# A change to a kernel

A Trainium2 kernel in raw Bass. Each change is traced through the code before it is run; then its result is given, and at the end why.

## The inputs

From the reference program:

~~~python
kernel_name = 'mk_conv_preact_d2_conv_nchw192_665ca9'
~~~

The reference program's inputs, by name, type and shape:

~~~text
x: float32 [16, 192, 32, 32]
L0_conv_ln_w: float32 [192]
L0_conv_ln_b: float32 [192]
L0_conv_w_up: float32 [192, 768]
L0_conv_b_up: float32 [768]
L0_conv_conv_k: float32 [384, 4]
L0_conv_conv_b: float32 [384]
L0_conv_w_q: float32 [384, 384]
L0_conv_w_k: float32 [384, 384]
L0_conv_w_i: float32 [1152, 12]
L0_conv_b_i: float32 [12]
L0_conv_w_f: float32 [1152, 12]
L0_conv_b_f: float32 [12]
L0_conv_skip: float32 [384]
L0_conv_mh_w: float32 [384]
L0_conv_mh_b: float32 [384]
L0_conv_w_down: float32 [384, 192]
L0_conv_b_down: float32 [192]
L0_conv_w_lin: float32 [192, 192]
L0_conv_b_lin: float32 [192]
L0_conv_conv2_w: float32 [192, 192, 3, 3]
L0_conv_conv2_b: float32 [192]
L0_conv_bn_g: float32 [192]
L0_conv_bn_b: float32 [192]
L1_conv_norm1_w: float32 [192]
L1_conv_norm1_b: float32 [192]
L1_conv_in_proj_w: float32 [902, 192]
L1_conv_conv_w: float32 [512, 4]
L1_conv_conv_b: float32 [512]
L1_conv_dt_bias: float32 [6]
L1_conv_A_log: float32 [6]
L1_conv_D_skip: float32 [6]
L1_conv_ssm_norm_w: float32 [384]
L1_conv_out_proj_w: float32 [192, 384]
L1_conv_norm2_w: float32 [192]
L1_conv_norm2_b: float32 [192]
L1_conv_ffn_w1: float32 [384, 192]
L1_conv_ffn_b1: float32 [384]
L1_conv_ffn_w2: float32 [192, 384]
L1_conv_ffn_b2: float32 [192]
~~~

## The kernel

This version passes the check below. Parts that the changes do not touch are left out, as marked.

~~~python
from contextlib import ExitStack
import concourse.bass as bass
from concourse import mybir
F32 = mybir.dt.float32
BF16 = mybir.dt.bfloat16
ALU = mybir.AluOpType
ACT = mybir.ActivationFunctionType
AX = mybir.AxisListType.X
B, C, HW = 16, 192, 32
T = HW * HW
CH = C // 2
INNER = 2 * C
G3 = INNER // 128
NT = T // 512
L = 128
NCH = T // L
# ... lines 17 to 34 left out
    at, out = 0, {}
# ... lines 36 to 44 left out
    def __init__(self, sem, per_image, unit=1):
        self.sem, self.per_image, self.unit = sem, per_image, unit
    def at(self, image, count):
        return (image * self.per_image + count) * self.unit
def later(image):
    return not (isinstance(image, int) and image == 0)
class Own:
    def __init__(self, sem):
        self.sem, self.count, self.per_image, self.image, self.before = sem, 0, 0, 0, 0
# ... lines 54 to 61 left out
    def step(self):
        self.count += 1
        return 1
    def value(self):
        return self.before + self.image * self.per_image + self.count
def over_images(eng, own, body, after=None, first=2):
# ... lines 68 to 79 left out
def layer0(nc, ctx, d, shared):
    def sb(name, shape, dt=F32):
        return ctx.enter_context(nc.sbuf_tensor(name, shape, dt))
    def signal(name, per_image, unit=1):
        return Signal(ctx.enter_context(nc.semaphore(name)), per_image, unit)
    bank = shared["bank"]
# ... lines 86 to 90 left out
    Wup = sb("Wup", [CH, 2, 2 * INNER])
    Wq = sb("Wq", [128, G3, INNER])
    Wk = sb("Wk", [128, G3, INNER])
# ... lines 94 to 101 left out
    arena = sb("arena", [128, NCH * NH0 * V0 + 2 * (NCH // 2) * INNER])
    w_num, w_dd = NCH * NH0 * V0, NCH // 2 * INNER
# ... lines 104 to 112 left out
    WT = arena[:, ATS["b_sel0"][1]:ATS["b_sel0"][1] + 2 * G3 * INNER].rearrange("p (c n) -> p c n", c=2 * G3)
# ... lines 114 to 122 left out
    KT = sb("KT", [128, 2, INNER])
# ... lines 124 to 207 left out
    own_v = Own(ctx.enter_context(nc.semaphore("vector_own")))
# ... lines 209 to 216 left out
    in_half = lambda k: slice(NORM[k][0] % 4 * INNER, (NORM[k][1] - NORM[k][0] // 4 * 4) * INNER)
# ... lines 218 to 249 left out
    def _(pool):
# ... lines 251 to 260 left out
        def body(i):
# ... lines 262 to 264 left out
            nc.gpsimd.tensor_tensor(X2[:, :, :], X2[:, :, :], XG[:, :, :], ALU.add).then_inc(rx_ready.sem, 1)
# ... lines 266 to 270 left out
            for c in range(NCH):
                for g in range(G3):
# ... lines 273 to 281 left out
                    if 2 <= j < 2 + G3:
                        nc.gpsimd.tensor_scalar(XA[:, j - 2, :], XA[:, j - 2, :], w128("skip", j - 2), w128("mh_b", j - 2),
                                                ALU.mult, ALU.add).then_inc(u_ready.sem, 1)
# ... lines 285 to 519 left out
    def _(act):
        A = nc.scalar.activation
# ... lines 522 to 532 left out
        def body(i, rest=True):
# ... lines 534 to 546 left out
            act.wait_ge(own_a.sem, own_a.value())
            for n in range(NT):
                A(RS[:, span(n)], RS[:, span(n)], ACT.Exp, scale=-0.5).then_inc(rs_ready.sem, 1)
            if has_conv:
                conv_out(i - 1, 1)
            for n in range(NT):
                act.wait_ge(hn_ready.sem, hn_ready.at(i, n + 1))
                for c in range(2):
                    A(H[:, c, span(n)], H[:, c, span(n)], ACT.Identity,
                      bias=w96("ln_b", c), scale=w96("ln_w", c)).then_inc(h_ready.sem, 1)
# ... lines 557 to 578 left out
            for c in range(NCH):
                act.wait_ge(vt_mm.sem, vt_mm.at(i, c + 1))
                A(heads(VE[:, c, :], V0)[:, :, 0:DH0], heads(bank[4 + c % 2][:, 0:INNER], DH0), ACT.Copy).then_inc(vt_evac.sem, 1)
# ... lines 582 to 589 left out
            act.wait_ge(own_a.sem, own_a.value())
            A(R[:, 2, :], R[:, 0, :], ACT.Abs).then_inc(own_a.sem, own_a.step())
            act.wait_ge(own_a.sem, own_a.value())
            A(R[:, 2, :], R[:, 2, :], ACT.Exp, scale=-1.0).then_inc(own_a.sem, own_a.step())
            act.wait_ge(own_a.sem, own_a.value())
            A(R[:, 2, :], R[:, 2, :], ACT.Ln, bias=1.0).then_inc(row_i.sem, 1)
            def queries(w):
                act.wait_ge(qk_mm.sem, qk_mm.at(i, w + 1))
                A(Q[:, w // 2, span(w % 2)], bank[w % 4][:, :], ACT.Copy).then_inc(q_evac.sem, 1)
            for w in range(4):
                queries(w)
            for part in range(3):
# ... lines 602 to 606 left out
                A(AB3[p, :, :], AB[p, :, :], ACT.Copy).then_inc(part_cast.sem, 1)
# ... lines 608 to 612 left out
            def keys(c):
# ... lines 614 to 616 left out
                A(KT[:, c % 2, :], bank[7][:, 0:INNER], ACT.Copy).then_inc(kt_evac.sem, 1)
# ... lines 618 to 644 left out
    def _(dve):
        V = nc.vector
# ... lines 647 to 658 left out
        def body(i, rest=True):
# ... lines 660 to 668 left out
            dve.wait_ge(own_v.sem, own_v.value())
# ... lines 670 to 674 left out
            dve.wait_ge(own_v.sem, own_v.value())
            V.tensor_tensor(gs[:, :, 2], gs[:, :, 0], gs[:, :, 6], ALU.subtract).then_inc(own_v.sem, own_v.step())
            dve.wait_ge(own_v.sem, own_v.value())
            V.tensor_tensor(gs[:, :, 2], gs[:, :, 2], gs[:, :, 2], ALU.mult).then_inc(gn_dev.sem, 1)
            dve.wait_ge(gn_var.sem, gn_var.at(i, 1))
            V.scalar_tensor_tensor(gs[:, :, 3], bank[6][0:CH, 8:10], GN_EPS, gs[:, :, 7],
                                   ALU.add, ALU.add).then_inc(gn_sum.sem, 1)
# ... lines 682 to 704 left out
            dve.wait_ge(own_v.sem, own_v.value())
            if later(i):
                dve.wait_ge(hT_evac.sem, hT_evac.at(i - 1, 6))
            for g in range(G3):
# ... lines 709 to 712 left out
                V.tensor_scalar(XA[:, g, :], XIN[:, g, 0:T], w128("conv_k", 4 * g), w128("conv_b", g),
                                ALU.mult, ALU.add).then_inc(own_v.sem, own_v.step())
                for t in range(1, TAPS):
                    dve.wait_ge(own_v.sem, own_v.value())
                    ins = V.scalar_tensor_tensor(
                        XA[:, g, :], XIN[:, g, t:t + T], w128("conv_k", 4 * g + t), XA[:, g, :], ALU.mult, ALU.add)
# ... lines 719 to 725 left out
            dve.wait_ge(own_v.sem, own_v.value())
            V.tensor_tensor_scan(R[:, 2, :], reset, R[:, 3, :], 0.0, ALU.mult, ALU.add).then_inc(own_v.sem, own_v.step())
            V.memset(MX[:, 0:1], 0.0).then_inc(own_v.sem, own_v.step())
            V.tensor_tensor_scan(MX[:, 1:1 + T], R[:, 3, :], R[:, 1, :], 0.0, ALU.add, ALU.max).then_inc(own_v.sem, own_v.step())
            dve.wait_ge(own_v.sem, own_v.value())
# ... lines 731 to 735 left out
            V.tensor_tensor(by_chunk(R[:, 0, :]), by_chunk(AB[0:12, 1, :]), spread(MX[:, 0:T:L]), ALU.add).then_inc(own_v.sem, own_v.step())
            V.tensor_tensor(by_chunk(R[:, 3, :]), by_chunk(AB[0:12, 0, :]),
                            spread(AB[0:12, 1, L - 1::L]), ALU.add).then_inc(row_gx.sem, 1)
# ... lines 739 to 756 left out
            def state(c):
# ... lines 758 to 768 left out
                for g in range(G3):
                    o = slice(g * HG * V0, (g + 1) * HG * V0)
                    ins = V.scalar_tensor_tensor(ST[:, o], ST[:, o], DEC[:, g, c:c + 1], TC[:, o], ALU.mult, ALU.add)
# ... lines 772 to 779 left out
            def total(c):
# ... lines 781 to 784 left out
                else:
                    dve.wait_ge(inter_used.sem, inter_used.at(i, c))
                    V.tensor_tensor(out, bank[6][:, 0:NH0 * V0], TI[:, :], ALU.add).then_inc(num_done.sem, 1)
# ... lines 788 to 793 left out
            def center(k):
# ... lines 795 to 798 left out
                dve.wait_ge(own_v.sem, own_v.value())
# ... lines 800 to 802 left out
                V.scalar_tensor_tensor(dd, sm[:, 1, at].unsqueeze(2).broadcast_to([128, n, DH0]),
                                       -1.0 / DH0, num[:, :, 0:DH0], ALU.mult, ALU.add).then_inc(dd_ready.sem, 1)
            def spread_of(k):
# ... lines 806 to 808 left out
                dve.wait_ge(own_v.sem, own_v.value())
                V.scalar_tensor_tensor(sm[:, 2, at], sm[:, 1, at], 1.0 / DH0, sm[:, 0, at],
                                       ALU.mult, ALU.add).then_inc(arg_ready.sem, 1)
            def normalise(k):
                dve.wait_ge(rho_ready.sem, rho_ready.at(i, k + 1))
                at, n, num, dd, _ = views(k)
                V.tensor_tensor(dd, dd, sm[:, 3, at].unsqueeze(2).broadcast_to([128, n, DH0]),
                                ALU.mult).then_inc(hn_tok.sem, 1)
            def gate(half):
                dve.wait_ge(u_ready.sem, u_ready.at(i, 3))
                for g in range(G3):
# ... lines 820 to 822 left out
                    V.scalar_tensor_tensor(TZ[:, :], bank[hT_bank[half * G3 + g]][:, :], w128("mh_w", g),
                                           XA[:, g, span(half)], ALU.mult, ALU.add).then_inc(hT_evac.sem, 1)
# ... lines 825 to 827 left out
            for c in range(NCH):
# ... lines 829 to 845 left out
                if 2 <= c <= 5:
                    normalise(c - 2)
# ... lines 848 to 851 left out
            normalise(4)
            spread_of(5)
            normalise(5)
# ... lines 855 to 860 left out
            for w in range(4):
                m, n = w // 2, w % 2
                dve.wait_ge(down_mm.sem, down_mm.at(i, w + 1))
                V.scalar_tensor_tensor(
                    YP[:, m, 1 + 16 * n:17 + 16 * n, 1:1 + HW], bank[w][0:CH, :].rearrange("p (r s) -> p r s", s=HW),
                    w96("b_down", m), X2[:, m, span(n)].rearrange("p (r s) -> p r s", s=HW), ALU.add, ALU.add).then_inc(y_done.sem, 1)
        over_images(dve, own_v, body, lambda i: body(i, rest=False))
def layer1(nc, ctx, d, shared, out):
    def sb(name, shape, dt=F32):
        return ctx.enter_context(nc.sbuf_tensor(name, shape, dt))
    def signal(name, per_image, unit=1):
        return Signal(ctx.enter_context(nc.semaphore(name)), per_image, unit)
    bank = shared["bank"]
# ... lines 874 to 876 left out
    KX = INNER + NS
    Win = sb("Win", [CH, 2, 2 * INNER + 2 * NS + NH1])
    Wout = sb("Wout", [128, G3, C])
    Wf1 = sb("Wf1", [CH, 2, INNER])
# ... lines 881 to 901 left out
    ZT = sb("ZT", [128, NCH, INNER])
    XT = sb("XT", [128, NCH, KX])
    XD = sb("XD", [128, 2, INNER])
    XW = sb("XW", [128, 2, INNER])
# ... lines 906 to 914 left out
    ST = sb("m_ST", [NS, INNER])
    TI = sb("m_TI", [128, INNER])
    YT = sb("YT", [128, NCH, INNER])
    JK = sb("JK", [128, INNER])
    SS = sb("SS", [128, NCH])
    RR = sb("RR", [128, NCH])
# ... lines 921 to 927 left out
    yt = YT[:, :, :].rearrange("p c n -> p (c n)")
# ... lines 929 to 935 left out
    setup = signal("m_setup", 0)
    n_setup = 11
    y_loaded = signal("y_loaded", 1, 16)
    x_loaded = signal("m_x_loaded", 1, 16)
    y_scaled = signal("y_scaled", 2)
    y_leaky = signal("y_leaky", 1)
    x1_ready = signal("x1_ready", 1)
    gn_stats = signal("m_gn_stats", 1)
    gn_mean = signal("m_gn_mean", 1)
    gn_dev = signal("m_gn_dev", 1)
    gn_var = signal("m_gn_var", 1)
    gn_sum = signal("m_gn_sum", 1)
    gn_rstd = signal("m_gn_rstd", 1)
    xg_ready = signal("m_xg_ready", 2)
    ln2 = {n: signal(f"ln2_{n}", c) for n, c in
           [("mean", 2), ("d", 2), ("sq", 2), ("var", 2), ("ln", 2), ("rs", 2), ("hn", 2), ("h", 4)]}
    ht_mm = signal("ht_mm", 4)
    ht_evac = signal("ht_evac", 4)
    hv_ready = signal("hv_ready", 1)
    hr_ready = signal("hr_ready", 1)
    ht_ready = signal("ht_ready", NCH)
    u_stored = signal("u_stored", 2, 16)
    u_loaded = signal("u_loaded", 1, 16)
    in_mm = signal("in_mm", 18)
    in_evac = signal("in_evac", 18)
    conv_done = signal("m_conv_done", XBC_T)
    xs_ready = signal("xs_ready", 5)
    row_sp = signal("row_sp", 1)
    cu_ready = signal("cu_ready", 1)
    part_cast = signal("m_part_cast", 3)
    part_left = signal("m_part_left", 2)
    row_w = signal("row_w", 1)
    row_we = signal("row_we", 1)
    g_ready = signal("g_ready", 2)
    w_ready = signal("w_ready", 1)
    dg_ready = signal("dg_ready", 1)
    gw_mm = signal("m_gw_mm", 2)
    gt_ready = signal("m_gt_ready", 2)
    xt_mm = signal("xt_mm", NCH)
    xt_evac = signal("xt_evac", NCH)
    xd_ready = signal("xd_ready", NCH)
    xw_ready = signal("xw_ready", NCH)
    xu_ready = signal("xu_ready", NCH)
    s_mm = signal("s_mm", NCH)
    e_mm = signal("e_mm", 2 * NCH)
    x_exp = signal("m_x_exp", 2 * NCH)
    p_ready = signal("m_p_ready", 2 * NCH)
    state_mm = signal("m_state_mm", NCH - 1)
    st_ready = signal("m_st_ready", NCH - 1)
    o_mm = signal("m_o_mm", NCH)
# ... lines 986 to 992 stand in the diff
    rr_ready = signal("rr_ready", NCH)
    yn_ready = signal("yn_ready", NCH)
    gT_mm = signal("gT_mm", NCH)
    gT_evac = signal("gT_evac", NCH)
    out_mm = signal("out_mm", 4)
    xf_ready = signal("xf_ready", 4)
    xf_copied = signal("xf_copied", 2)
    xs_added = signal("xs_added", 1)
    xx_ready = signal("xx_ready", 4)
    xx_moved = signal("xx_moved", 1)
    f1_mm = signal("f1_mm", 6)
    f1_evac = signal("f1_evac", 6)
    f2_mm = signal("f2_mm", 4)
    out_ready = signal("out_ready", 4)
    stored = signal("stored", 1, 16)
    own_v = Own(ctx.enter_context(nc.semaphore("m_vector_own")))
    own_f = Own(ctx.enter_context(nc.semaphore("m_vector_front_own")))
    own_a = Own(ctx.enter_context(nc.semaphore("m_scalar_own")))
    block_ctx = ctx.enter_context(nc.Block())
    x_in = d["x"].rearrange("b (c p) h w -> b p c (h w)", p=CH)
    x_out = out.rearrange("b (c p) h w -> b p c (h w)", p=CH)
    u_by_token = d["u"].rearrange("b (g c p n) -> b g p c n", g=2, p=128, n=C)
    u_by_channel = d["u"].rearrange("b (c p t) -> b p c t", c=2, t=T)
    y_in = d["yc"].rearrange("b p (c t) -> b p c t", c=2)
    span = lambda n: slice(n * 512, (n + 1) * 512)
    chunk = lambda c: slice(c * L, (c + 1) * L)
    heads = lambda ap: ap.rearrange("p (h v) -> p h v", v=DH1)
    has_main = lambda k: not (isinstance(k, int) and k < 1)
    has_back = lambda k: not (isinstance(k, int) and k < 2)
    in_order = (8, 9, 6, 7, 0, 1, 2, 3, 4, 5) + tuple(range(10, 18))
    in_bank = tuple(n % 4 for n in range(10)) + (4, 5, 2, 3, 0, 1, 4, 5)
    def tile_rows(w):
        return (slice(INNER + (w // 2) * 128, INNER + (w // 2 + 1) * 128) if w < 8
                else slice(2 * INNER + 2 * NS, 2 * INNER + 2 * NS + NH1))
    @block_ctx.sync
    def _(sp):
        loads = [
            (Win[:, :, :], d["w_in"].rearrange("(c p) n -> p c n", p=CH)),
            (Wout[:, :, :], d["w_out"].rearrange("(c p) n -> p c n", p=128)),
            (Wf1[:, :, :], d["w_f1"].rearrange("(c p) n -> p c n", p=CH)),
            (Wf2[:, :, :], d["w_f2"].rearrange("(c p) n -> p c n", p=128)),
            (n1[:, :, :], d["norm1"].rearrange("p (k n) -> p k n", k=2)),
            (sel[:, :], d["select"][0:96, ATS["a_sel1"][0]:ATS["b_sel1"][1]]),
        ]
        for dst, src in loads:
            sp.dma_start(dst, src).then_inc(loaded.sem, 16)
        assert len(loads) == 6
        def store(i):
            sp.wait_ge(out_ready.sem, out_ready.at(i, 4))
            sp.dma_start(x_out[i], OUT[:, :, :]).then_inc(stored.sem, 16)
# ... lines 1043 to 1047 left out
                if later(k):
                    sp.wait_ge(conv_done.sem, conv_done.at(k - 1, XBC_T))
                sp.dma_start(XL, x_in[k]).then_inc(x_loaded.sem, 16)
            if has_back(k):
                store(k - 2)
            if front:
                for g in range(2):
                    sp.wait_ge(ht_ready.sem, ht_ready.at(k, NCH // 2 * (g + 1)))
                    sp.dma_start(u_by_token[k][g], HT[:, g, :, :]).then_inc(u_stored.sem, 16)
                sp.wait_ge(u_stored.sem, u_stored.at(k, 2))
                if later(k):
                    sp.wait_ge(in_mm.sem, in_mm.at(k - 1, 18))
                sp.dma_start(U[:, :, :], u_by_channel[k]).then_inc(u_loaded.sem, 16)
        over_images(sp, None, body, lambda k: body(k, False), first=3)
        store(B - 1)
        sp.wait_ge(stored.sem, stored.at(B - 1, 1))
    @block_ctx.gpsimd
    def _(pool):
        pool.memset(CU3[:, :], 0.0).then_inc(setup.sem, 1)
        pool.memset(GWD[:, :], 0.0).then_inc(setup.sem, 1)
        pool.memset(XBC[:, :, 0:PAD], 0.0).then_inc(setup.sem, 1)
        pool.memset(ones[:, :], 1.0).then_inc(setup.sem, 1)
        rsqrt = lambda o, x: nc.gpsimd.tensor_tensor(
            o, x, eps[0:x.shape[0], 1:2].broadcast_to(list(x.shape)), ALU.pow)
        ffn_bias = shared["w96_pair"]("ffn_b2").unsqueeze(2).broadcast_to([CH, 2, T])
        pool.wait_ge(setup.sem, n_setup - 2)
        rsqrt(bns[:, :, 3], bns[:, :, 2]).then_inc(setup.sem, 1)
        pool.wait_ge(setup.sem, n_setup)
        def body(k, front=True):
            i = k - 1
            if has_back(k):
                pool.wait_ge(ln2["var"].sem, ln2["var"].at(k - 2, 2))
                pool.wait_ge(xx_ready.sem, xx_ready.at(k - 2, 4))
                nc.gpsimd.tensor_tensor(OUT[:, :, :], XX[:, :, :], ffn_bias, ALU.add).then_inc(xx_moved.sem, 1)
            if has_main(k):
                if has_back(k):
                    pool.wait_ge(xx_moved.sem, xx_moved.at(k - 2, 1))
                pool.wait_ge(xg_ready.sem, xg_ready.at(i, 2))
                nc.gpsimd.tensor_tensor(XX[:, :, :], X1[:, :, :], XG[:, :, :], ALU.add).then_inc(xs_added.sem, 1)
            if front:
                if has_main(k):
                    pool.wait_ge(xs_added.sem, xs_added.at(i, 1))
                pool.wait_ge(y_leaky.sem, y_leaky.at(k, 1))
                pool.wait_ge(x_loaded.sem, x_loaded.at(k, 1))
                nc.gpsimd.tensor_tensor(X1[:, :, :], Y0[:, :, :], XL, ALU.add).then_inc(x1_ready.sem, 1)
                pool.wait_ge(gn_sum.sem, gn_sum.at(k, 1))
                rsqrt(gs[:, :, 5], gs[:, :, 3]).then_inc(gn_rstd.sem, 1)
            if not has_main(k):
                pool.wait_ge(hv_ready.sem, hv_ready.at(k, 1))
                rsqrt(hmv[:, :, 3], hmv[:, :, 2]).then_inc(hr_ready.sem, 1)
                return
            def reciprocal(c):
                pool.wait_ge(ms_ready.sem, ms_ready.at(i, c + 1))
                rsqrt(RR[:, c:c + 1], SS[:, c:c + 1]).then_inc(rr_ready.sem, 1)
            for c in range(NCH):
                pool.wait_ge(xt_evac.sem, xt_evac.at(i, c + 1))
                if c == 0:
                    pool.wait_ge(gt_ready.sem, gt_ready.at(i, 1))
                x = heads(XT[:, c, 0:INNER])
                by_head = lambda ap: ap.unsqueeze(2).broadcast_to([128, NH1, DH1])
                if c >= 2:
                    pool.wait_ge(o_mm.sem, o_mm.at(i, c - 1))
                    pool.wait_ge(state_mm.sem, state_mm.at(i, c - 1))
                nc.gpsimd.tensor_tensor(heads(XD[:, c % 2, :]), x, by_head(GT[:, c, 12:18]), ALU.mult).then_inc(xd_ready.sem, 1)
                nc.gpsimd.tensor_tensor(heads(XW[:, c % 2, :]), x, by_head(GT[:, c, 6:12]), ALU.mult).then_inc(xw_ready.sem, 1)
# ... lines 1113 to 1122 stand in the diff
                if c == 6 and front:
                    pool.wait_ge(hv_ready.sem, hv_ready.at(k, 1))
                    rsqrt(hmv[:, :, 3], hmv[:, :, 2]).then_inc(hr_ready.sem, 1)
            reciprocal(NCH - 2)
            reciprocal(NCH - 1)
        over_images(pool, None, body, lambda k: body(k, False), first=3)
        pool.wait_ge(ln2["var"].sem, ln2["var"].at(B - 1, 2))
        pool.wait_ge(xx_ready.sem, xx_ready.at(B - 1, 4))
        nc.gpsimd.tensor_tensor(OUT[:, :, :], XX[:, :, :], ffn_bias, ALU.add).then_inc(xx_moved.sem, 1)
    @block_ctx.tensor
    def _(pe):
        mm = nc.tensor.matmul
        pe.wait_ge(loaded.sem, 6 * 16)
        pe.wait_ge(setup.sem, n_setup)
        def average(i, kind, src, ready, count):
            b = 4 if kind == "mean" else 6
            for n in range(NT):
                pe.wait_ge(ready.sem, ready.at(i, count if kind == "mean" else n + 1))
                for c in range(2):
                    last = mm(bank[b + n][0:CH, :], mean_w[0:CH, :], src[:, c, span(n)], start=(c == 0), stop=(c == 1))
                last.then_inc(ln2[kind].sem, 1)
        def ffn1(p, taken):
            pe.wait_ge(ln2["h"].sem, ln2["h"].at(p, 4))
            for w in range(6):
                m, n = w // 2, w % 2
                if taken and w < 4:
                    pe.wait_ge(in_evac.sem, in_evac.at(p + 1, taken - 5 + w))
                if w >= 4:
                    pe.wait_ge(f1_evac.sem, f1_evac.at(p, w - 3))
                for c in range(2):
                    last = mm(bank[(taken + w) % 4][:, :], Wf1[:, c, m * 128:(m + 1) * 128], H2[:, c, span(n)],
                              start=(c == 0), stop=(c == 1))
                last.then_inc(f1_mm.sem, 1)
        def ffn2(p, part, taken):
            pe.wait_ge(f1_evac.sem, f1_evac.at(p, 6))
            for w in (2 * part, 2 * part + 1):
                m, n = w // 2, w % 2
                for c in range(G3):
                    last = mm(bank[(taken + 6 + w) % 4][0:CH, :], Wf2[:, c, m * CH:(m + 1) * CH], F[:, c, span(n)],
                              start=(c == 0), stop=(c == 2))
                last.then_inc(f2_mm.sem, 1)
        def group_mean(k):
            pe.wait_ge(gn_stats.sem, gn_stats.at(k, 1))
            if has_main(k):
                pe.wait_ge(in_evac.sem, in_evac.at(k - 1, 18))
            mm(bank[5][0:CH, 0:4], group[0:CH, :], gs[:, :, 0:2], start=True, stop=True).then_inc(gn_mean.sem, 1)
        def group_spread(k):
            pe.wait_ge(gn_dev.sem, gn_dev.at(k, 1))
            mm(bank[5][0:CH, 8:10], group[0:CH, :], gs[:, :, 2], start=True, stop=True).then_inc(gn_var.sem, 1)
        def by_token(k, q):
            pe.wait_ge(xg_ready.sem, xg_ready.at(k, 2))
            if has_main(k):
                pe.wait_ge(xt_evac.sem, xt_evac.at(k - 1, q + 3))
            elif q:
                pe.wait_ge(ht_evac.sem, ht_evac.at(k, q))
            for j in range(4):
                c, half = 2 * q + j // 2, j % 2
                last = nc.tensor.transpose(bank[7][:, CH * j:CH * j + CH], XG[:, half, chunk(c)], ident[0:CH, 0:CH])
            last.then_inc(ht_mm.sem, 1)
        def body(k, front=True):
# ... lines 1183 to 1189 left out
            def project(first, last_one):
                for pos in range(first, last_one):
# ... lines 1192 to 1202 left out
                    for c in range(2):
# ... lines 1204 to 1207 left out
                        else:
                            last = mm(b[:, 0:INNER], U[:, c, chunk(w - 10)], Win[:, c, 0:INNER], **flags)
# ... lines 1210 to 1236 left out
            def tokens(c):
# ... lines 1238 to 1246 left out
                nc.tensor.transpose(bank[7][:, INNER:KX], BS[:, chunk(c)], ident[0:NS, 0:NS]).then_inc(xt_mm.sem, 1)
# ... lines 1248 to 1266 left out
            def state(c):
# ... lines 1268 to 1272 left out
                mm(bank[6][0:NS, 0:INNER], XT[:, c, INNER:KX], XW[:, c % 2, :], start=True, stop=True).then_inc(state_mm.sem, 1)
            def outputs(c):
                pe.wait_ge(xd_ready.sem, xd_ready.at(i, c + 1))
                if c:
                    pe.wait_ge(o_used.sem, o_used.at(i, c))
# ... lines 1278 to 1284 left out
            def inter(c):
# ... lines 1286 to 1288 left out
                mm(bank[5][:, 0:INNER], CS[:, chunk(c)], ST[:, :], start=True, stop=True).then_inc(inter_mm.sem, 1)
            def by_channel(c):
                pe.wait_ge(yn_ready.sem, yn_ready.at(i, c + 1))
# ... lines 1292 to 1297 left out
                for g in range(G3):
                    last = nc.tensor.transpose(bank[7][:, g * L:(g + 1) * L], YT[:, c, 128 * g:128 * g + 128], ident)
# ... lines 1300 to 1344 left out
    def _(act):
        A = nc.scalar.activation
# ... lines 1347 to 1355 left out
        def deviations(i, dst):
# ... lines 1357 to 1359 left out
            for n in range(NT):
                act.wait_ge(ln2["ln"].sem, ln2["ln"].at(i, n + 1))
                A(dst[:, span(n)], dst[:, span(n)], ACT.Exp, scale=-0.5).then_inc(ln2["rs"].sem, 1)
        def affine(i, buf, w, b):
            for n in range(NT):
                act.wait_ge(ln2["hn"].sem, ln2["hn"].at(i, n + 1))
                for c in range(2):
                    A(buf[:, c, span(n)], buf[:, c, span(n)], ACT.Identity,
                        bias=w96(b, c), scale=w96(w, c)).then_inc(ln2["h"].sem, 1)
# ... lines 1369 to 1373 left out
        def by_token(k, q):
            act.wait_ge(ht_mm.sem, ht_mm.at(k, q + 1))
            A(HT[:, q // 2, 2 * (q % 2):2 * (q % 2) + 2, :], bank[7][:, 0:2 * C]
              .rearrange("p (c n) -> p c n", c=2), ACT.Copy).then_inc(ht_evac.sem, 1)
        def body(k, front=True):
            i, p = k - 1, k - 2
            if front:
                act.wait_ge(y_loaded.sem, y_loaded.at(k, 1))
                for c in range(2):
                    A(Y0[:, c, :], Y0[:, c, :], ACT.Identity, bias=bns[:, c, 5:6], scale=bns[:, c, 4:5]).then_inc(y_scaled.sem, 1)
# ... lines 1384 to 1388 left out
            def projected(first, last_one):
                for pos in range(first, last_one):
# ... lines 1391 to 1393 left out
                    if w < 8:
                        A(XBC[:, w // 2, PAD + (w % 2) * 512:PAD + (w % 2 + 1) * 512], b[:, :], ACT.Copy).then_inc(in_evac.sem, 1)
                    elif w < 10:
                        A(R[:, 0, span(w % 2)], b[0:NH1, :], ACT.Identity, bias=rows("dt_bias")[0:NH1, :]).then_inc(in_evac.sem, 1)
                    else:
                        A(ZT[:, w - 10, :], b[:, 0:INNER], ACT.Silu).then_inc(in_evac.sem, 1)
            def cast(part):
# ... lines 1401 to 1405 left out
                A(CU3[q, :], CU[q, :], ACT.Copy).then_inc(part_cast.sem, 1)
# ... lines 1407 to 1415 left out
            projected(6, 7)
            act.wait_ge(own_a.sem, own_a.value())
            A(R[:, 1, :], R[:, 1, :], ACT.Exp, scale=-1.0).then_inc(own_a.sem, own_a.step())
            projected(7, 8)
            act.wait_ge(own_a.sem, own_a.value())
            A(R[:, 1, :], R[:, 1, :], ACT.Ln, bias=1.0).then_inc(row_sp.sem, 1)
            projected(8, 10)
            cast(0)
            if has_back(k):
                deviations(p, RS2)
            A(GWD[64:64 + NH1, :], R[:, 0, :], ACT.Copy).then_inc(g_ready.sem, 1)
            A(GWD[0:NH1, :], CU[0:NH1, :], ACT.Exp).then_inc(g_ready.sem, 1)
            act.wait_ge(row_w.sem, row_w.at(i, 1))
            A(R[:, 1, :], R[:, 1, :], ACT.Exp).then_inc(row_we.sem, 1)
            projected(10, 13)
            cast(1)
            projected(13, 14)
            if has_back(k):
                affine(p, H2, "norm2_w", "norm2_b")
            projected(14, 18)
            cast(2)
            act.wait_ge(conv_done.sem, conv_done.at(i, 1))
            A(BS[:, :], CV[0:NS, 3, :], ACT.Silu).then_inc(xs_ready.sem, 1)
            A(CS[:, :], CV[NS:2 * NS, 3, :], ACT.Silu).then_inc(xs_ready.sem, 1)
            for g in range(2):
                act.wait_ge(conv_done.sem, conv_done.at(i, g + 2))
                A(CV[:, g, :], CV[:, g, :], ACT.Silu).then_inc(xs_ready.sem, 1)
            if has_back(k):
                inner(p, 18)
            act.wait_ge(conv_done.sem, conv_done.at(i, 4))
            A(CV[:, 2, :], CV[:, 2, :], ACT.Silu).then_inc(xs_ready.sem, 1)
            act.wait_ge(xg_ready.sem, xg_ready.at(i, 2))
            for c in range(2):
                A(XF[:, c, :], XG[:, c, :], ACT.Copy).then_inc(xf_copied.sem, 1)
            def tokens(c):
                act.wait_ge(xt_mm.sem, xt_mm.at(i, c + 1))
                A(XT[:, c, :], bank[7][:, 0:KX], ACT.Copy).then_inc(xt_evac.sem, 1)
            def exps(c):
                for r in range(2):
                    j = 2 * c + r
                    act.wait_ge(e_mm.sem, e_mm.at(i, j + 1))
                    if j >= 2:
                        act.wait_ge(p_ready.sem, p_ready.at(i, j - 1))
                    else:
                        act.wait_ge(w_ready.sem, w_ready.at(i, 1))
                    A(XB[:, r, :], bank[2 + r][:, 0:HB * L], ACT.Exp).then_inc(x_exp.sem, 1)
            def square_sum(c):
                act.wait_ge(y_gated.sem, y_gated.at(i, c + 1))
                if c:
                    act.wait_ge(ss_ready.sem, ss_ready.at(i, c))
                A(JK[:, :], YT[:, c, :], ACT.Square, accum_out=SS[:, c:c + 1]).then_inc(ss_ready.sem, 1)
# ... lines 1467 to 1472 stand in the diff
            for c in range(NCH):
                if c + 1 < NCH:
                    exps(c + 1)
                if c + 2 < NCH:
                    tokens(c + 2)
                if c >= 1:
# ... lines 1479 to 1489 stand in the diff
            affine(p, H2, "norm2_w", "norm2_b")
            inner(p, 0)
        over_images(act, None, body, lambda k: body(k, False), first=3)
        last_back(B - 1)
    @block_ctx.vector
    def _(dve):
        V = nc.vector
        dve.wait_ge(loaded.sem, 6 * 16)
        for c in range(2):
            V.bn_aggr(bns[:, c, 0:2], bn[:, c, :]).then_inc(own_v.sem, own_v.step())
        dve.wait_ge(own_v.sem, own_v.value())
        V.tensor_scalar(bns[:, :, 2], bns[:, :, 1], GN_EPS, None, ALU.add).then_inc(own_v.sem, own_v.step())
        dve.wait_ge(own_v.sem, own_v.value())
        for g in range(G3):
            ins = V.tensor_scalar(Wout[:, g, :], Wout[:, g, :], w128("ssm_w", g), None, ALU.mult)
            ins.then_inc(*((own_v.sem, own_v.step()) if g else (setup.sem, 1)))
        V.tensor_copy(identb[:, :], ident).then_inc(setup.sem, 1)
        V.tensor_copy(maskb[:, :, :], cst("causal").unsqueeze(1).broadcast_to([128, HB, L])).then_inc(setup.sem, 1)
        V.tensor_copy(a_sel[:, :, :], sel[:, 0:NH1 * L].rearrange("p (g n) -> p g n", g=2)).then_inc(setup.sem, 1)
        dve.wait_ge(setup.sem, n_setup - 2)
        dve.wait_ge(setup.sem, n_setup - 1)
        V.tensor_copy(b_sel[:, :, :], sel[:, NH1 * L:].rearrange("p (g n) -> p g n", g=NH1)).then_inc(own_v.sem, own_v.step())
        V.tensor_scalar(rows("A_log")[0:NH1, :], R[:, 0, 0:1], -1.0, None, ALU.mult).then_inc(own_v.sem, own_v.step())
        V.tensor_tensor(bns[:, :, 4], bns[:, :, 3], shared["w96_pair"]("bn_g"), ALU.mult).then_inc(own_v.sem, own_v.step())
        dve.wait_ge(own_v.sem, own_v.value())
        V.tensor_tensor(bns[:, :, 3], bns[:, :, 0], bns[:, :, 4], ALU.mult).then_inc(own_v.sem, own_v.step())
        dve.wait_ge(own_v.sem, own_v.value())
        V.tensor_tensor(bns[:, :, 5], shared["w96_pair"]("bn_b"), bns[:, :, 3], ALU.subtract).then_inc(setup.sem, 1)
        dve.wait_ge(setup.sem, n_setup)
        def deviate(i, src, dst):
            for n in range(NT):
                dve.wait_ge(ln2["mean"].sem, ln2["mean"].at(i, n + 1))
                V.tensor_tensor(dst[:, :, span(n)], src[:, :, span(n)],
                                  bank[4 + n][0:CH, :].unsqueeze(1).broadcast_to([CH, 2, 512]),
                                  ALU.subtract).then_inc(ln2["d"].sem, 1)
        def scale(i, buf, rs):
            for n in range(NT):
                dve.wait_ge(ln2["rs"].sem, ln2["rs"].at(i, n + 1))
                V.tensor_tensor(buf[:, :, span(n)], buf[:, :, span(n)],
                                  rs[:, span(n)].unsqueeze(1).broadcast_to([CH, 2, 512]), ALU.mult).then_inc(ln2["hn"].sem, 1)
        def group_stats(k):
            dve.wait_ge(x1_ready.sem, x1_ready.at(k, 1))
            for c in range(2):
                for n in range(NT):
                    V.bn_stats(gst[:, c, 6 * n:6 * n + 6], X1[:, c, span(n)]).then_inc(own_f.sem, own_f.step())
            dve.wait_ge(own_f.sem, own_f.value())
            V.memset(gs[:, 0, 3:4], 0.0).then_inc(own_f.sem, own_f.step())
            V.bn_aggr(gs[:, 0, 0:2], gst[:, 0, :]).then_inc(own_f.sem, own_f.step())
            V.bn_aggr(gs[:, 1, 0:2], gst[:, 1, :]).then_inc(gn_stats.sem, 1)
        def group_deviation(k):
            dve.wait_ge(gn_mean.sem, gn_mean.at(k, 1))
            V.tensor_copy(gs[:, :, 6:8], bank[5][0:CH, 0:4].rearrange("p (c s) -> p c s", c=2)).then_inc(own_f.sem, own_f.step())
            dve.wait_ge(own_f.sem, own_f.value())
            V.tensor_tensor(gs[:, :, 2], gs[:, :, 0], gs[:, :, 6], ALU.subtract).then_inc(own_f.sem, own_f.step())
            dve.wait_ge(own_f.sem, own_f.value())
            V.tensor_tensor(gs[:, :, 2], gs[:, :, 2], gs[:, :, 2], ALU.mult).then_inc(gn_dev.sem, 1)
        def group_variance(k):
            dve.wait_ge(gn_var.sem, gn_var.at(k, 1))
            V.scalar_tensor_tensor(gs[:, :, 3], bank[5][0:CH, 8:10], GN_EPS, gs[:, :, 7],
                                   ALU.add, ALU.add).then_inc(gn_sum.sem, 1)
# ... lines 1550 to 1561 left out
        def token_moments(k, q):
            dve.wait_ge(own_f.sem, own_f.value())
# ... lines 1564 to 1566 left out
        def token_center(k, q):
            dve.wait_ge(own_f.sem, own_f.value())
# ... lines 1569 to 1571 left out
            if q == 3:
                V.tensor_scalar(hmv[:, :, 2], hmv[:, :, 1], GN_EPS, None, ALU.add).then_inc(hv_ready.sem, 1)
        def token_norm(k, g):
            dve.wait_ge(own_f.sem, own_f.value())
            dve.wait_ge(hr_ready.sem, hr_ready.at(k, 1))
            for c in range(4 * g, 4 * g + 4):
                V.scalar_tensor_tensor(ht(c), ht(c), hmv[:, c, 3:4], n1[:, 1, :],
                                       ALU.mult, ALU.add).then_inc(ht_ready.sem, 1)
        def finish(p, taken):
            dve.wait_ge(xx_moved.sem, xx_moved.at(p, 1))
            for w in range(4):
                m, n = w // 2, w % 2
                dve.wait_ge(f2_mm.sem, f2_mm.at(p, w + 1))
                V.tensor_tensor(OUT[:, m, span(n)], bank[(taken + 6 + w) % 4][0:CH, :], OUT[:, m, span(n)], ALU.add).then_inc(out_ready.sem, 1)
        def body(k, front=True):
# ... lines 1587 to 1608 left out
            def convolve(g):
# ... lines 1610 to 1614 left out
                V.tensor_scalar(CV[:, g, :], XBC[:, g, 0:T], w128("m_conv_w", 4 * g), w128("m_conv_b", g),
                                ALU.mult, ALU.add).then_inc(own_v.sem, own_v.step())
                for t in range(1, TAPS):
                    dve.wait_ge(own_v.sem, own_v.value())
                    ins = V.scalar_tensor_tensor(
                        CV[:, g, :], XBC[:, g, t:t + T], w128("m_conv_w", 4 * g + t), CV[:, g, :], ALU.mult, ALU.add)
# ... lines 1621 to 1630 left out
            V.scalar_tensor_tensor(R[:, 0, :], R[:, 0, :], 0.0, R[:, 1, :], ALU.max, ALU.add).then_inc(own_v.sem, own_v.step())
            dve.wait_ge(own_v.sem, own_v.value())
            V.tensor_scalar(R[:, 1, :], R[:, 0, :], rows("A_log")[0:NH1, :], None, ALU.mult).then_inc(own_v.sem, own_v.step())
            dve.wait_ge(own_v.sem, own_v.value())
            V.tensor_tensor_scan(CU[0:NH1, :], reset, R[:, 1, :], 0.0, ALU.mult, ALU.add).then_inc(cu_ready.sem, 1)
            dve.wait_ge(cu_ready.sem, cu_ready.at(i, 1))
            by_chunk = lambda ap: ap.rearrange("p (c l) -> p c l", l=L)
            V.scalar_tensor_tensor(by_chunk(R[:, 1, :]), by_chunk(CU[0:NH1, :]), -1.0,
                                   CU[0:NH1, L - 1::L].unsqueeze(2).broadcast_to([NH1, NCH, L]),
                                   ALU.mult, ALU.add).then_inc(row_w.sem, 1)
            convolve(0)
            split(0)
            dve.wait_ge(g_ready.sem, g_ready.at(i, 2))
            V.tensor_tensor(DG[:, :, :], GWD[0:NH1, L - 1::L].unsqueeze(2).broadcast_to([NH1, NCH, NH1]),
                            ident[0:NH1, 0:NH1].unsqueeze(1).broadcast_to([NH1, NCH, NH1]), ALU.mult).then_inc(dg_ready.sem, 1)
            dve.wait_ge(row_we.sem, row_we.at(i, 1))
            V.tensor_tensor(GWD[32:32 + NH1, :], R[:, 1, :], R[:, 0, :], ALU.mult).then_inc(w_ready.sem, 1)
            if has_back(k):
                scale(p, H2, RS2)
            split(1)
            convolve(1)
            convolve(2)
            if front:
                group_stats(k)
                group_deviation(k)
            if has_back(k):
                finish(p, 18)
            if front:
                group_variance(k)
            dve.wait_ge(gw_mm.sem, gw_mm.at(i, 2))
            V.tensor_copy(GT[:, :, :], bank[6][:, 0:18 * NCH].rearrange("p (c n) -> p c n", c=NCH)).then_inc(gt_ready.sem, 1)
            V.tensor_copy(DEC[:, :, :], bank[6][0:NS, 256:256 + NH1 * NCH].rearrange("p (c n) -> p c n", c=NCH)).then_inc(gt_ready.sem, 1)
            def weigh(c):
                for r in range(2):
                    j = 2 * c + r
                    dve.wait_ge(x_exp.sem, x_exp.at(i, j + 1))
                    if j >= 4:
                        dve.wait_ge(o_mm.sem, o_mm.at(i, c - 1))
                    V.tensor_tensor(PB[:, j % 4, :].rearrange("p (h t) -> p h t", t=L),
                                    XB[:, r, :].rearrange("p (h t) -> p h t", t=L),
                                    bank[c % 2][:, 0:L].unsqueeze(1).broadcast_to([128, HB, L]), ALU.mult).then_inc(p_ready.sem, 1)
            def state(c):
                dve.wait_ge(state_mm.sem, state_mm.at(i, c + 1))
                if c == 0:
                    if later(i):
                        dve.wait_ge(inter_mm.sem, inter_mm.at(i - 1, NCH - 1))
                    V.tensor_copy(ST[:, :], bank[6][0:NS, 0:INNER]).then_inc(st_ready.sem, 1)
                    return
                dve.wait_ge(inter_mm.sem, inter_mm.at(i, c))
                dve.wait_ge(st_ready.sem, st_ready.at(i, c))
                V.tensor_tensor(heads(ST[:, :]), heads(ST[:, :]),
                                DEC[:, c, :].unsqueeze(2).broadcast_to([NS, NH1, DH1]), ALU.mult).then_inc(own_v.sem, own_v.step())
                dve.wait_ge(own_v.sem, own_v.value())
# ... lines 1684 to 1713 stand in the diff
            for c in range(NCH):
                if c < NCH - 1:
# ... lines 1716 to 1723 stand in the diff
                    if 2 <= c <= 5:
                        token_moments(k, c - 2)
                    if 3 <= c <= 5:
                        token_center(k, c - 3)
                    if c == 5:
                        token_center(k, 3)
                    if c == 7:
                        token_norm(k, 0)
                total(c)
                if c >= 1:
                    mean_square(c - 1)
# ... lines 1735 to 1742 stand in the diff
                n, m = w // 2, w % 2
                dve.wait_ge(out_mm.sem, out_mm.at(i, w + 1))
                V.tensor_tensor(XF[:, m, span(n)], bank[w][0:CH, :], XF[:, m, span(n)], ALU.add).then_inc(xf_ready.sem, 1)
                V.tensor_tensor(XX[:, m, span(n)], bank[w][0:CH, :], XX[:, m, span(n)], ALU.add).then_inc(xx_ready.sem, 1)
        def last_back(p):
            deviate(p, XF, H2)
            scale(p, H2, RS2)
            finish(p, 0)
        over_images(dve, None, body, lambda k: body(k, False), first=3)
        last_back(B - 1)
def program(nc, d, out):
    with ExitStack() as ctx:
        def sb(name, shape, dt=F32):
            return ctx.enter_context(nc.sbuf_tensor(name, shape, dt))
        bank = [ctx.enter_context(nc.psum_tensor(f"bank{n}", [128, 512], F32)) for n in range(8)]
        w96, w128, rows, consts = (sb("col96", [CH, W96]), sb("col128", [128, W128]), sb("rows_sb", [12, 4]),
                                   sb("consts_sb", [128, WC]))
        shared = {
            "bank": bank, "consts": consts, "eps": sb("eps", [128, 2]), "bn": sb("bn", [CH, 2, B * 12]),
            "w96_sb": w96, "w128_sb": w128, "rows_sb": rows, "n_setup0": 21,
            "setup_done": Signal(ctx.enter_context(nc.semaphore("setup_done")), 0),
            "w96": lambda n, c: w96[:, AT96[n][0] + c:AT96[n][0] + c + 1],
            "w96_pair": lambda n: w96[:, AT96[n][0]:AT96[n][1]],
            "w128": lambda n, c, k=1: w128[:, AT128[n][0] + c:AT128[n][0] + c + k],
            "rows": lambda n: rows[:, ROWS.index(n):ROWS.index(n) + 1],
            "cst": lambda n: consts[:, ATC[n][0]:ATC[n][1]],
        }
        d["yc"] = nc.dram_tensor("yc", (B, CH, 2 * T), F32, kind=d.get("yc_kind", "Internal")).ap()
        d["u"] = nc.dram_tensor("u", (B, C * T), F32, kind="Internal").ap()
        with ExitStack() as ctx0:
            layer0(nc, ctx0, d, shared)
        if "yc_kind" not in d:
            with ExitStack() as ctx1:
                layer1(nc, ctx1, d, shared, out)
def constants():
    import numpy as np
    c = {n: np.zeros((128, w), np.float32) for n, w in (CONSTS | SELECT).items()}
    c["ident"][:] = np.eye(128)
    s, t = np.arange(128)[:, None], np.arange(L)[None, :]
    c["causal"][:] = np.where(s <= t, 0.0, -1e30)
    v = c["block"].reshape(128, HG, V0)
    for h in range(HG):
        v[DH0 * h:DH0 * h + DH0, h] = 1.0
    size = C // 32
    for p in range(CH):
        c["group"][p, p // size * size:p // size * size + size] = 1.0 / size
    c["mean"][:CH] = 1.0 / C
    e = c["expand"].reshape(128, G3, 128)
    a0, b0 = c["a_sel0"].reshape(128, G3, HG, L), c["b_sel0"].reshape(128, NH0, 128)
    for h in range(NH0):
# ... lines 1793 to 1805 left out
def laid_out(q):
# ... lines 1807 to 1822 left out
    gate = np.zeros((3 * INNER, 44), f)
# ... lines 1824 to 1849 left out
~~~

## The check

Each version is built for the chip and then run in the instruction-level simulator with its race detector on. The run must end, and the outputs must be finite and agree with the reference within bounds. A version can fail by a data race, a semaphore race, a deadlock, NaN or inf, wrong values, a read of memory that it has not written, or a refusal by the build. The simulator fills memory that was never written with NaN and refuses most reads of bytes that still belong to an earlier tile. The race detector takes semaphore waits and drains, with what follows from them, as order. Queue order serves between TensorE's matmuls and transposes, except in the row-tile case below; on another engine it does not order a compute instruction's write after an earlier compute instruction's read, whatever the distance. It also counts as data races, when nothing orders them, two engines on one PSUM bank and 32-partition quadrant, reads included; two matmuls from different row tiles of one tiling mode into one bank and quadrant; and two Pool instructions in which different Q7 cores both read or both write the same 16 partitions, the cores being counted from each operand's start partition. A wait on an engine's compute instruction covers its earlier compute instructions. Most reads of SBUF or PSUM bytes last written under another tensor's name are refused, padding included.

## Change 1, to the kernel above

~~~diff
--- before.py
+++ after.py
@@ -986,7 +986,7 @@
     inter_mm = signal("m_inter_mm", NCH - 1)
     inter_used = signal("m_inter_used", NCH - 1)
     o_used = signal("o_used", NCH)
-    y_summed = signal("y_summed", NCH - 2)
+    y_summed = signal("y_summed", NCH - 1)
     y_gated = signal("y_gated", NCH)
     ss_ready = signal("ss_ready", NCH)
     ms_ready = signal("ms_ready", NCH)
@@ -1113,10 +1113,9 @@
                 pool.wait_ge(xw_ready.sem, xw_ready.at(i, c + 1))
                 nc.gpsimd.tensor_tensor(x, x, by_head(w128("D", 0, NH1)), ALU.mult).then_inc(xu_ready.sem, 1)
                 if c >= 1:
-                    if c == 1:
-                        pool.wait_ge(o_used.sem, o_used.at(i, 1))
-                    else:
-                        pool.wait_ge(y_summed.sem, y_summed.at(i, c - 1))
+                    pool.wait_ge(o_used.sem, o_used.at(i, c))
+                    nc.gpsimd.tensor_tensor(YT[:, c - 1, :], YT[:, c - 1, :], XT[:, c - 1, 0:INNER], ALU.add).then_inc(y_summed.sem, 1)
+                    pool.wait_ge(y_summed.sem, y_summed.at(i, c))
                     nc.gpsimd.tensor_tensor(YT[:, c - 1, :], YT[:, c - 1, :], ZT[:, c - 1, :], ALU.mult).then_inc(y_gated.sem, 1)
                 if c >= 2:
                     reciprocal(c - 2)
@@ -1467,6 +1466,9 @@
             def channels(c):
                 act.wait_ge(gT_mm.sem, gT_mm.at(i, c + 1))
                 A(GC[:, :, chunk(c)], bank[7][:, 0:INNER].rearrange("p (g t) -> p g t", g=G3), ACT.Copy).then_inc(gT_evac.sem, 1)
+            def normalise(c):
+                act.wait_ge(rr_ready.sem, rr_ready.at(i, c + 1))
+                A(YT[:, c, :], YT[:, c, :], ACT.Copy, scale=RR[:, c:c + 1]).then_inc(yn_ready.sem, 1)
             tokens(0)
             exps(0)
             tokens(1)
@@ -1479,11 +1481,16 @@
                     square_sum(c - 1)
                 if c < 4 and front:
                     by_token(k, c)
+                if c >= 2:
+                    normalise(c - 2)
                 if c >= 3:
                     channels(c - 3)
             square_sum(NCH - 1)
-            for c in range(NCH - 3, NCH):
-                channels(c)
+            channels(NCH - 3)
+            normalise(NCH - 2)
+            normalise(NCH - 1)
+            channels(NCH - 2)
+            channels(NCH - 1)
         def last_back(p):
             squares(p, H2, SQ2)
             deviations(p, RS2)
@@ -1684,30 +1691,26 @@
                 V.tensor_tensor(ST[:, :], ST[:, :], bank[6][0:NS, 0:INNER], ALU.add).then_inc(st_ready.sem, 1)
             def total(c):
                 if c:
+                    dve.wait_ge(o_used.sem, o_used.at(i, c))
                     dve.wait_ge(inter_mm.sem, inter_mm.at(i, c))
                     V.tensor_tensor(heads(TI[:, :]), heads(bank[5][:, 0:INNER]),
                                     GT[:, c, 0:6].unsqueeze(2).broadcast_to([128, NH1, DH1]), ALU.mult).then_inc(inter_used.sem, 1)
                 dve.wait_ge(o_mm.sem, o_mm.at(i, c + 1))
                 if c == 0:
-                    dve.wait_ge(xu_ready.sem, xu_ready.at(i, 1))
-                    V.tensor_tensor(YT[:, c, :], bank[4][:, 0:INNER], XT[:, c, 0:INNER], ALU.add).then_inc(o_used.sem, 1)
+                    V.tensor_copy(YT[:, c, :], bank[4][:, 0:INNER]).then_inc(o_used.sem, 1)
                     return
                 dve.wait_ge(inter_used.sem, inter_used.at(i, c))
                 V.tensor_tensor(YT[:, c, :], bank[4][:, 0:INNER], TI[:, :], ALU.add).then_inc(o_used.sem, 1)
+                if c < NCH - 1:
+                    return
                 dve.wait_ge(o_used.sem, o_used.at(i, c + 1))
                 dve.wait_ge(xu_ready.sem, xu_ready.at(i, c + 1))
-                if c < NCH - 1:
-                    V.tensor_tensor(YT[:, c, :], YT[:, c, :], XT[:, c, 0:INNER], ALU.add).then_inc(y_summed.sem, 1)
-                    return
                 V.tensor_tensor(YT[:, c, :], YT[:, c, :], XT[:, c, 0:INNER], ALU.add).then_inc(own_v.sem, own_v.step())
                 dve.wait_ge(own_v.sem, own_v.value())
                 V.tensor_tensor(YT[:, c, :], YT[:, c, :], ZT[:, c, :], ALU.mult).then_inc(y_gated.sem, 1)
             def mean_square(c):
                 dve.wait_ge(ss_ready.sem, ss_ready.at(i, c + 1))
                 V.tensor_scalar(SS[:, c:c + 1], SS[:, c:c + 1], 1.0 / INNER, 1e-5, ALU.mult, ALU.add).then_inc(ms_ready.sem, 1)
-            def normalise(c):
-                dve.wait_ge(rr_ready.sem, rr_ready.at(i, c + 1))
-                V.tensor_scalar(YT[:, c, :], YT[:, c, :], RR[:, c:c + 1], None, ALU.mult).then_inc(yn_ready.sem, 1)
             weigh(0)
             if front:
                 group_norm(k)
@@ -1716,8 +1719,6 @@
                     state(c)
                 if c + 1 < NCH:
                     weigh(c + 1)
-                if c >= 2:
-                    normalise(c - 2)
                 if front:
                     if 1 <= c <= 4:
                         token_stats(k, c - 1)
@@ -1735,8 +1736,6 @@
                 if front and c == 7:
                     token_norm(k, 1)
             mean_square(NCH - 1)
-            normalise(NCH - 2)
-            normalise(NCH - 1)
             dve.wait_ge(xf_copied.sem, xf_copied.at(i, 2))
             dve.wait_ge(xs_added.sem, xs_added.at(i, 1))
             for w in range(4):
~~~

### Trace

1. The diff, hunk by hunk.
 - `y_summed` goes from 6 to 7 counts per image.
 - Pool, trips c = 1..7: it waits on `o_used` c, adds `XT[:, c-1]` into `YT[:, c-1]` (`y_summed`), waits for that, then multiplies by ZT (`y_gated`).
 - Activation gains `normalise(c)`: Copy with `scale=RR[:, c:c+1]`, in place on YT, incrementing `yn_ready`.
 - The Activation loop calls `normalise(c - 2)` before `channels(c - 3)`, and the tail is reordered.
 - VectorE `total(c)`: a wait on `o_used` c is added before the TI write; chunk 0 becomes a plain copy from bank 4; chunks 1..6 return after adding TI; chunk 7 is unchanged.
 - VectorE loses `normalise`, its in-loop call and the two tail calls.

2. Counts. Pool increments `y_summed` on trips 1..7, seven times, which matches NCH - 1. Trip 1 waits for 1 and trip 7 for 7. `o_used` has eight increments, all from VectorE. `yn_ready` has six from trips 2..7 plus two in the tail, eight in all. `y_gated` has seven from Pool and one from VectorE. The totals agree with the declarations.

3. Is Pool's new read of `XT[:, c-1]` ordered after Pool's own product written there? On trip 1 that product is the `xu_ready` instruction of trip 0. Trip 1 then passes `pool.wait_ge(xw_ready.sem, xw_ready.at(i, c + 1))`, a wait on a later Pool instruction, which covers it. The same holds on trip 4 and trip 7. Partitions 0..127 are used on both sides, so each core stays on its own 16.

4. Is YT valid for Pool? On trip 1, `o_used` 1 is the VectorE copy of chunk 0. On trip 7, `o_used` 7 is the TI add of chunk 6. The following product waits on `y_summed` c, so the read after write on Pool is closed. The operands are all SBUF, which suits Pool, as the Trainium skill's PSUM page bars Pool from PSUM only.

5. TI reuse. `total(4)` overwrites TI, which the add of `total(3)` read. The new wait `o_used.at(i, c)` = 4 is that add. At the next image, `total(1)` waits on `o_used` 1 of that image, a later VectorE instruction. TI is safe. Bank 4 is handed back through `o_used` as before.

6. Activation's `normalise(c)` rewrites YT chunk c, which `square_sum(c)` read on the same engine. `rr_ready` c+1 follows Pool's reciprocal, which waits on `ms_ready` c+1, which follows `mean_square(c)`, which waits on `ss_ready` c+1. The chain returns to the square itself. RR is an SBUF [128, 1] scale, which ACTIVATE accepts as a pointer operand. TensorE reads YT after `yn_ready`.

7. Is there a cycle of waits? Activation trip 5, `normalise(3)`, needs `rr_ready` 4 from Pool trip 5, which needs `ms_ready` 4 from VectorE trip 4, after `square_sum(3)` on Activation trip 4, after Pool's gate of chunk 3 on trip 4. Each link steps backwards. In the tail, `channels(5)` needs `yn_ready` 6 from trip 7, and `normalise(6)` needs Pool's tail reciprocal. No cycle shows in the printed lines; TensorE's call order is left out.

8. XT and ZT at the next image. Activation overwrites them only after the earlier `square_sum` waits on `y_gated`, which cover Pool's reads if the count means what it is taken to mean. That leads to the count itself.

9. `y_gated` has two incrementing engines: Pool's seventh (chunk 6, trip 7) and VectorE's (chunk 7). Activation trip 7 runs `square_sum(6)`, which waits for `y_gated.at(i, 7)`. Can VectorE's increment arrive before Pool's seventh?

10. In the old code VectorE's trip 7 called `normalise(5)` before `total(7)`, waiting on `rr_ready.at(i, 6)`. Pool's `reciprocal(5)` stands on trip 7 after `y_gated` for chunk 6. That wait therefore covered Pool's seventh increment, and VectorE's increment came strictly eighth. The removed block carried this wait.

11. What orders them now? The waits of `total(7)`, apart from that on `own_v`, which is VectorE's own:
 - `o_used` 7 and 8 and `inter_used` are VectorE's own.
 - `inter_mm` 7 and `o_mm` 8 are TensorE's; the printed part of `outputs(7)` waits on `xd_ready` 8 and `o_used` 7. `xd_ready` 8 is early on Pool's trip 7, before the gate.
 - `xu_ready.at(i, 8)` is the Pool instruction directly before the `if c >= 1:` block, so it does not cover the add or the gate of chunk 6.

12. Other routes before `total(7)`: `mean_square(5)` on VectorE trip 6 waits on `ss_ready` 6, that is `y_gated` 6 only. `token_norm(k, 0)` at c = 7 waits on `hr_ready`, issued on Pool's trip 6. `weigh(7)` on trip 6 depends on `exps(7)`, which opens Activation trip 6. None reaches Pool's gate of chunk 6. `mean_square(6)`, which would, comes after `total(7)`.

13. Could TensorE carry the order through `by_channel(5)`, which needs `yn_ready` 6? Only if it preceded `outputs(7)`. Its partner `channels(5)` stands after the Activation loop. TensorE's loop order is left out, so this stays a small doubt.

14. Consequence. After `xu_ready` 8, Pool still has an add, a wait and a multiply for chunk 6, while VectorE runs an add and a multiply for chunk 7. VectorE may finish first, since the Trainium skill's GPSIMD page puts two-input elementwise work on Pool at about twice VectorE's time. Then `y_gated` reaches 7 with Pool at six, and `square_sum(6)` reads chunk 6 while Pool still writes it. The wait for 7 can be met by either engine's increment.

15. Weighing. Buffer handovers, counts and operand rules close. The one fault is the shared `y_gated`, whose increments lost their order with the removed `rr_ready` wait. It exists from the first main image, and a detector that compares increments against a wait need not see the bad timing. The data race on YT chunk 6 is its consequence. The forecast is a semaphore race, with some doubt for the omitted TensorE order.

Verdict before the run: it fails with a semaphore race (chance of passing: 12 in 100).

### Result

The version failed with a semaphore race.

~~~text
SemaphoreRace: DVE (I-9361) increments semaphore 230:y_gated from 7 to 8 and is not ordered after Activation (I-8122)'s wait for it >= 7, which can be met by Pool (I-5449) (incremented it to 7) and also by this update: on hardware the wait may pass after either.
~~~

## Trying a fix

Steps 9 to 14 found this fault: VectorE's I-9361 takes `y_gated` to 8 unordered after Pool's I-5449, which made the 7 that Activation's I-8122 awaits. The repair can order chunk 7's increment after Pool's seventh; a wait directly before that VectorE multiply does so.

~~~diff
--- before.py
+++ after.py
@@ -1708,4 +1708,5 @@
                 V.tensor_tensor(YT[:, c, :], YT[:, c, :], XT[:, c, 0:INNER], ALU.add).then_inc(own_v.sem, own_v.step())
                 dve.wait_ge(own_v.sem, own_v.value())
+                dve.wait_ge(y_gated.sem, y_gated.at(i, c))
                 V.tensor_tensor(YT[:, c, :], YT[:, c, :], ZT[:, c, :], ALU.mult).then_inc(y_gated.sem, 1)
             def mean_square(c):
~~~

At c = 7 the new wait needs Pool's seventh count, so VectorE's increment becomes strictly eighth and cannot meet the wait for 7. Pool's gate of chunk 6 needs `o_used` 7 from `total(6)`, already issued, so no cycle appears, and no count changes. The remaining risk is a second fault behind this one, such as an ordering in the omitted TensorE loop or at the next image that leaned on the moved `normalise`. Chance of passing: 87 in 100.

The patched version passed the check.

The pass confirms that one wait for Pool's seventh `y_gated` count, placed before VectorE's chunk 7 product, is enough, and that no second fault shows in this check; the patched version was not run on a chip. It cures the fault. It gives up the overlap of that product with Pool's add and product for chunk 6. VectorE's chunk 7 adds stay free. The order after Pool's seventh increment was not the only one that could serve: an order after Activation's wait for 7 would meet the rule too. A separate semaphore for chunk 7, awaited by `square_sum(7)`, would keep the overlap. No run tested either.

## Why change 1 failed

A wait for a count is safe from an increment that it did not count, and that could stand in for one that it counted, only if that increment is ordered after the wait or after the increments that it counted. The message names the uncounted increment and the wait; the missing order is read from the code. Before the change, the `rr_ready` 6 wait in VectorE's `normalise(5)` supplied it. No chip run is shown, but a chip could likely give wrong values: engines are independent, so the wait can pass while Pool still writes `YT[:, 6, :]`.

The trace in hindsight. The forecast was right, by the right cause. Steps 9 to 11 decided it, and they hold.

Step 10 claims only that VectorE's increment came strictly eighth. The printed lines do not show that it also came after Activation's wait, and the step does not claim it. The patched version restores the same kind of order, after the counted increments, and passes.

Step 8's reading of XT and ZT holds in spite of the fault: `square_sum(7)` waits for `y_gated` 8, which needs all eight increments, whatever their order. Steps 7 and 13 rested on TensorE's call order, which is left out. The failed run settles step 13's doubt, since no such route ordered the increment, and the pass of the patched version bears out step 7: no deadlock appeared.

To carry over. When work moves from one engine to another, list the waits that leave with the removed calls, and for each semaphore that two engines increment check, for each wait that does not count one engine's increment, that this increment is still ordered after the wait or after the increments that the wait counted.
